# A change to a kernel

A Trainium2 kernel in Tile for eight cores. Each change is traced through the code before it is run; then its result is given, and at the end why.

## The inputs

From the reference program:

~~~python
kernel_name = 'mk_sandwich_d2_jaxref_r8_121982'
~~~

The reference program's inputs, by name, type and shape, before any split over the cores:

~~~text
L0_attn_X: bfloat16 [2, 1024, 128]
L0_attn_W_qkv: bfloat16 [128, 3072]
L0_attn_W_out: bfloat16 [1024, 128]
L0_ffn_norm_weight: bfloat16 [128]
L0_ffn_router_w: bfloat16 [8, 128]
L0_ffn_sw1: bfloat16 [128, 512]
L0_ffn_sb1: bfloat16 [512]
L0_ffn_sw2: bfloat16 [512, 128]
L0_ffn_sb2: bfloat16 [128]
L0_ffn_ew1: bfloat16 [8, 128, 512]
L0_ffn_eb1: bfloat16 [8, 512]
L0_ffn_ew2: bfloat16 [8, 512, 128]
L0_ffn_eb2: bfloat16 [8, 128]
L1_attn_Wq: bfloat16 [2048, 128]
L1_attn_Wk: bfloat16 [2048, 128]
L1_attn_Wv: bfloat16 [2048, 128]
L1_attn_Wo: bfloat16 [128, 2048]
L1_attn_lambda_q1: bfloat16 [8, 128]
L1_attn_lambda_k1: bfloat16 [8, 128]
L1_attn_lambda_q2: bfloat16 [8, 128]
L1_attn_lambda_k2: bfloat16 [8, 128]
L1_attn_rms_scale: bfloat16 [256]
L1_ffn_w1_w: bfloat16 [512, 128]
L1_ffn_w1_s: bfloat16 [512]
L1_ffn_w2_w: bfloat16 [512, 128]
L1_ffn_w2_s: bfloat16 [512]
L1_ffn_h1_w: bfloat16 [512, 512]
L1_ffn_h1_s: bfloat16 [512]
L1_ffn_h2_w: bfloat16 [512, 512]
L1_ffn_h2_s: bfloat16 [512]
L1_ffn_w3_w: bfloat16 [128, 512]
L1_ffn_w3_s: bfloat16 [128]
~~~

## The kernel

This version passes the check below. Parts that the changes do not touch are left out, as marked.

~~~python
import math
import concourse.bass as bass
from concourse import mybir
from concourse.masks import make_identity
AF = mybir.ActivationFunctionType
ALU = mybir.AluOpType
AX = mybir.AxisListType.X
ENG = mybir.EngineType
BF, F16, F32, I32, U32 = (
    mybir.dt.bfloat16,
    mybir.dt.float16,
    mybir.dt.float32,
    mybir.dt.int32,
    mybir.dt.uint32,
)
LAMBDA_INIT = 0.8 - 0.6 * math.exp(-0.3)
GROUPS = [list(range(8))]
SC0 = 0.125
SC1 = 1.0 / math.sqrt(128.0)
ACT_SET = (1, 4, 7)
L0_LIMIT = 68.0
L1_LIMIT = 78.0
F16_LIMIT = 3.0e7
def input_shard_spec():
    every = ("core_a", "core_b", "hbm")
    spec = {
        "L0_attn_W_qkv": (None, every),
        "L0_attn_W_out": (every, None),
        "L1_attn_Wo": (None, every),
    }
    for n in ("Wq", "Wk", "Wv", "lambda_q1", "lambda_k1", "lambda_q2", "lambda_k2"):
        spec["L1_attn_" + n] = (every, None)
    return spec
class Clock:
    def __init__(self):
        self.t = {"P": 0.0, "A": 0.0, "D": 0.0, "G": 0.0}
        self.w, self.r, self.by = {}, {}, {}
        self.mark = 0.0
        self.rate = 1.95
    def cost(self, e, name, out, ins, kw):
        n = out.free_size()
        wide = out.dtype == F32 or any(str(i.space).endswith("PSUM") for i in ins)
        if e == "P":
            l = kw.get("lhsT", ins[0])
            if l.dtype == F32:
                return 4.1 * n / self.rate + 60
            if l.shape[0] == 64:
                return 186.0
            return n / self.rate + (11 if n == 65 else 2)
        if e == "A":
            return 60 + 0.83 * n
        if e == "G":
            return 500.0 if n <= 64 else 150 + 1.1 * n
        n = max([n] + [i.free_size() for i in ins if not i.dtype == BF])
        return 70 + (1.05 if wide else 0.55) * n + 60 * sum(1 for i in ins if i.free_size() == 1)
    def see(self, e, name, a, kw):
        aps = [v for v in a if isinstance(v, bass.AP)]
        out = kw.get("out")
        if out is None:
            if not aps:
                return
            out, aps = aps[0], aps[1:]
        ins = aps + [v for k, v in kw.items() if isinstance(v, bass.AP) and k not in ("out", "accum_out")]
        outs = [out] + ([kw["accum_out"]] if kw.get("accum_out") is not None else [])
        t = self.t[e]
        for i in ins:
            t = max(t, self.w.get(i.name, 0.0) + LAG.get((self.by.get(i.name), e), 100))
        for o in outs:
            t = max(t, self.r.get(o.name, 0.0))
            if self.by.get(o.name) != e:
                t = max(t, self.w.get(o.name, 0.0))
        end = t + self.cost(e, name, out, ins, kw)
        self.t[e] = end
        lat = 120 if e == "P" else 0
        for i in ins:
            self.r[i.name] = max(self.r.get(i.name, 0.0), end)
        for o in outs:
            self.w[o.name] = max(self.w.get(o.name, 0.0), end + lat)
            self.by[o.name] = e
        self.mark = max(self.mark, end + lat)
class Engine:
    def __init__(self, clock, key, eng):
        self.c, self.k, self.e = clock, key, eng
    def __getattr__(self, name):
        f = getattr(self.e, name)
        def call(*a, **kw):
            r = f(*a, **kw)
            self.c.see(self.k, name, a, kw)
            return r
        return call
class Stream:
    def __init__(self, gen, prio, low=False):
        self.gen, self.prio, self.low, self.gate = gen, prio, low, 0.0
LAG = {("D", "D"): 125, ("D", "G"): 150, ("D", "P"): 130, ("D", "A"): 130, ("P", "P"): 0, ("A", "A"): 0, ("G", "G"): 0}
POLL = "poll"
GO = "go"
def kernel(tc, ins, outs):
    nc = tc.nc
    ck = Clock()
    V, S, G, T = Engine(ck, "D", nc.vector), Engine(ck, "A", nc.scalar), Engine(ck, "G", nc.gpsimd), Engine(ck, "P", nc.tensor)
    out = outs[0]
    with (
        tc.tile_pool(name="cst", bufs=1) as cst,
        tc.tile_pool(name="ps", bufs=1, space=bass.MemoryType.PSUM) as ps,
    ):
        cur = {}
        bank = {}
        def free_at(tag):
            n = bank.get(tag, [None])[0]
            return max(ck.w.get(n, 0.0), ck.r.get(n, 0.0))
        def ptile(tag, shape, dt=F32):
            n = 2 if tag == "S" else 1
            t = ps.tile(shape, dt, name="ps" + tag, tag=tag, bufs=n)
            q = bank.setdefault(tag, [])
            if len(q) == n:
                ck.r[t[:].name] = free_at(tag)
                q.pop(0)
            q.append(t[:].name)
            return t
        def wk(shape, dt, name, **kw):
            return cur["wk"].tile(shape, dt, name=name, **kw)
        def st(shape, dt, name, **kw):
            return cur["st"].tile(shape, dt, name=name, **kw)
        x = [cst.tile([128, 8, 128], BF, name="x%d" % b) for b in range(2)]
# ... lines 125 to 127 left out
        W = cst.tile([128, 384], BF, name="W")
        nc.scalar.dma_start(out=W[:], in_=ins["L0_attn_W_qkv"][:, :])
        Wo0 = cst.tile([128, 128], BF, name="Wo0")
# ... lines 131 to 133 left out
        rows = cst.tile([128, 128], BF, name="rows")
        G.memset(rows[:], 0.0)
        wq1 = cst.tile([128, 2, 128], BF, name="wq1")
        wk1 = cst.tile([128, 2, 128], BF, name="wk1")
        wv1 = cst.tile([128, 2, 128], BF, name="wv1")
        wo1 = cst.tile([128, 256], BF, name="wo1")
        def col(n):
            return ins[n].rearrange("(c p) -> c p", p=128)
# ... lines 142 to 163 left out
        ew1 = cst.tile([128, 9, 512], BF, name="ew1")
        ew2 = cst.tile([128, 9, 4, 128], BF, name="ew2")
        b2 = cst.tile([9, 128], BF, name="b2")
        w1n = cst.tile([128, 4, 128], BF, name="w1n")
        w2n = cst.tile([128, 4, 128], BF, name="w2n")
        h1n = cst.tile([128, 4, 512], BF, name="h1n")
        h2n = cst.tile([128, 4, 512], BF, name="h2n")
        w3n = cst.tile([128, 512], BF, name="w3n")
# ... lines 172 to 180 left out
        nc.sync.dma_start(out=h2n[:], in_=ins["L1_ffn_h2_w"].rearrange("(c p) f -> p c f", p=128))
        nc.sync.dma_start(out=w3n[:], in_=ins["L1_ffn_w3_w"][:, :])
        id32 = cst.tile([128, 128], F32, name="id32")
        make_identity(nc, id32[:])
        ones32 = cst.tile([128, 128], F32, name="ones32")
        G.memset(ones32[:], 1.0)
        bd = cst.tile([128, 128], F32, name="bd")
# ... lines 188 to 190 left out
        mhalf = cst.tile([128, 8], F32, name="mhalf")
        G.memset(mhalf[:], -0.5)
        onesb = cst.tile([128, 1], BF, name="onesb")
        G.memset(onesb[:], 1.0)
        iota = cst.tile([128, 8], F32, name="iota")
        for e in range(8):
            G.memset(iota[:, e : e + 1], float(e))
        cbt = [cst.tile([128, 9], F32, name="cbt%d" % r) for r in range(2)]
        for r in range(2):
            G.memset(cbt[r][:, 8:9], 1.0)
        idb = cst.tile([128, 128], BF, name="idb")
        idh = cst.tile([128, 128], F16, name="idh")
# ... lines 203 to 205 left out
        vec = cst.tile([128, 68], F32, name="vec")
        vecb = cst.tile([128, 36], BF, name="vecb")
        nb1 = cst.tile([128, 36], F32, name="nb1")
        gam = cst.tile([128, 1], F32, name="gam")
        gF = cst.tile([128, 1], F32, name="gF")
        cbias = cst.tile([9, 128], F32, name="cbias")
        fi = cst.tile([1, 1], I32, name="fi")
        w1T = cst.tile([128, 512], BF, name="w1T")
        w2T = cst.tile([128, 512], BF, name="w2T")
        h1T = cst.tile([128, 4, 512], BF, name="h1T")
        h2T = cst.tile([128, 4, 512], BF, name="h2T")
        w3T = cst.tile([128, 4, 128], BF, name="w3T")
        held = {}
        side_tags = ["A", "B"]
        timed = [False]
        slots = [False]
        def now():
            return ck.t["P"]
        def acq(*tags):
            while True:
                free = [t for t in tags if not held.get(t) and (not timed[0] or free_at(t) <= now() + 150)]
                if free:
                    t = min(free, key=free_at)
                    held[t] = True
                    return t
                yield POLL
        def rel(t):
            held[t] = False
        def run(g):
            while True:
                try:
                    next(g)
                except StopIteration as e:
                    return e.value
        side = []
        def add(gen, prio, low=False):
            side.append(Stream(gen, prio, low))
            side.sort(key=lambda x: x.prio)
        def pump(lo=-1, hi=99):
            for x in list(side):
# ... lines 246 to 254 left out
                if y is None:
                    x.gate = ck.mark
                elif y is POLL or y is GO:
                    x.gate = 0.0
                    if ck.mark == 0.0 and y is POLL:
                        continue
                else:
                    x.gate = ck.w.get(y[:].name, 0.0)
                return True
            return False
        def wait_for(cond):
            n = 0
            while not cond():
                if not pump():
                    ck.t["P"] += 50
                    n += 1
                    assert n < 20000, [(x.gen.gi_code.co_name, x.gate, now()) for x in side]
        def fill(end, slack, urgent=900):
            first = True
            while first or now() + 300 < end + slack:
                if pump():
                    first = False
                elif now() + 50 < end:
                    ck.t["P"] += 50
                else:
                    break
            while now() + 300 < end + urgent and pump(0, 1.5):
                pass
        def urgent(n, lo=0.0):
            for _ in range(n):
                if not pump(lo, 0.75):
                    break
        def evac(dst, src):
            if timed[0] and not slots[0] and ck.t["A"] < ck.t["D"] + 100:
                S.copy(dst, src)
            else:
                V.tensor_copy(dst, src)
        def exchange(dst, src, pattern, kind):
            with tc.collective(replica_groups=GROUPS, shared_outs=[dst[:]], sems=1) as cc:
                (recv,) = cc.sems
                inc = cc.remote_dma_broadcast_einops(dst[:], src, remote_sem=recv, **{kind: pattern})
                cc.wait_inc(recv, inc, acquire=[dst[:]])
            ck.t["G"] = max(ck.t["G"], ck.w.get(src.name, 0.0)) + 300
            ck.w[dst[:].name] = ck.t["G"] + 3300
        def network(safe):
            D0 = F32 if safe else F16
            D1 = F32 if safe else BF
            sfx = "s" if safe else "f"
            NW = 514 if safe else 520
            def guard():
# ... lines 305 to 320 left out
                m = wk([128, 128], F32, "gm", bufs=1)
                S.copy(m[:], pm[:, 0, :])
                f2 = wk([128, 2], F32, "f2")
                V.tensor_scalar(out=f2[:], in0=pf[:], scalar1=1e17, scalar2=1.0, op0=ALU.min, op1=ALU.max)
# ... lines 325 to 351 left out
            def alloc0(b):
                t = "s" if safe else "%d" % b
                hT[b] = st([128, 8, 128], D0, "hT", tag="hT" + t)
                KT[b] = st([128, 8, 128], D0, "KT", tag="KT" + t)
                QT[b] = st([128, 8, 128], D0, "QT", tag="QT" + t)
                Va[b] = st([128, 8, 2, 65], D0, "Va", tag="Va" + t)
                G.memset(Va[b][:, :, :, 64:65], 1.0)
            xc = [st([128, 128], F32, "xc", tag="xc%d" % b) for b in range(2)]
            mu = [st([128, 2], F32, "mu", tag="mu%d" % b) for b in range(2)]
            def scaled(o, i, g, eng):
                if safe:
                    V.tensor_copy(o, i)
                elif eng == "v":
                    V.tensor_scalar(out=o, in0=i, scalar1=g, scalar2=0.0, op0=ALU.mult, op1=ALU.add)
                else:
                    S.activation(o, i, AF.Copy, scale=g)
            def norm0(b, half, fast):
                sl = slice(4 * half, 4 * half + 4)
                cs = range(4 * half, 4 * half + 4)
                s6 = wk([128, 4, 6], F32, "s6")
                rs = wk([128, 4], F32, "rs0", bufs=2)
# ... lines 373 to 379 left out
                return rs
            def apply0(b, half, rs, act):
                h = wk([128, 4, 128], D0, "h0", tag="h0" + sfx, bufs=2)
                nm = wk([128, 4], F32, "nm0", bufs=2)
                sl = slice(4 * half, 4 * half + 4)
                if act:
                    V.scalar_tensor_tensor(out=nm[:], in0=mv0[b][:, sl, 0], scalar=-1.0, in1=rs[:], op0=ALU.mult, op1=ALU.mult)
                for i in range(4):
                    c = 4 * half + i
                    if act and i >= 2:
                        S.activation(h[:, i, :], x[b][:, c, :], AF.Identity, scale=rs[:, i : i + 1], bias=nm[:, i : i + 1])
                    else:
                        V.tensor_scalar(out=h[:, i, :], in0=x[b][:, c, :], scalar1=mv0[b][:, c, 0:1], scalar2=rs[:, i : i + 1], op0=ALU.subtract, op1=ALU.mult)
                return h
            def flip0(b, half, h, tag, eng):
                pt = ptile(tag, [128, 4, 128], D0)
                for i in range(4):
                    T.transpose(pt[:, i, :], h[:, i, :], ident[D0][:])
                o = hT[b][:, 4 * half : 4 * half + 4, :]
                if eng == "v":
                    V.tensor_copy(o, pt[:])
                else:
                    S.copy(o, pt[:])
            def proj(b, i, half, dst, g, tag, eng):
                pk = ptile(tag, [128, 4, 128])
                T.matmul(pk[:], lhsT=Wd[:, i:384:3], rhs=hT[b][:, 4 * half : 4 * half + 4, :], start=True, stop=True)
                scaled(dst[:, 4 * half : 4 * half + 4, :], pk[:], g, eng)
            def vproj(b, half, tag, eng):
                pk = ptile(tag, [128, 4, 128])
                for i in range(4):
                    T.matmul(pk[:, i, :], lhsT=hT[b][:, 4 * half + i, :], rhs=Wd[:, 2:384:3], start=True, stop=True)
                scaled(Va[b][:, 4 * half : 4 * half + 4, :, 0:64], pk[:].rearrange("p i (h d) -> p i h d", h=2), gF[:], eng)
            def own(b):
                V.tensor_copy(mu[b][:], mv0[b][:, bass.ds(pid, 1), :].rearrange("p a f -> p (a f)"))
                V.tensor_scalar(out=xc[b][:], in0=x[b][:, bass.ds(pid, 1), :].rearrange("p a f -> p (a f)"), scalar1=mu[b][:, 0:1], scalar2=0.0, op0=ALU.subtract, op1=ALU.add)
            def head(b):
                alloc0(b)
                gg = guard() if not safe else iter(())
                rs = [None, None]
                next(gg, None)
                rs[0] = norm0(b, 0, True)
                next(gg, None)
                rs[1] = norm0(b, 1, True)
                next(gg, None)
                h0 = apply0(b, 0, rs[0], not safe)
                next(gg, None)
                flip0(b, 0, h0, "A", "v")
                h1 = apply0(b, 1, rs[1], not safe)
                next(gg, None)
                proj(b, 1, 0, KT[b], gF[:], "O", "v")
                proj(b, 0, 0, QT[b], gam[:], "E", "s")
                flip0(b, 1, h1, "B", "v")
                proj(b, 1, 1, KT[b], gF[:], "A", "s")
                vproj(b, 0, "O", "v")
                vproj(b, 1, "E", "v")
            def head_late(b):
                alloc0(b)
                rs = [norm0(b, half, False) for half in range(2)]
                yield rs[0]
                for half in range(2):
                    h = apply0(b, half, rs[half], False)
                    yield
                    t = yield from acq(*side_tags)
                    flip0(b, half, h, t, "v")
                    rel(t)
                for half in range(2):
                    for i, dst, g in ((1, KT[b], gF), (0, QT[b], gam)):
                        yield hT[b]
                        t = yield from acq(*side_tags)
                        proj(b, i, half, dst, g[:], t, "v")
                        rel(t)
                    yield hT[b]
                    t = yield from acq(*side_tags)
                    vproj(b, half, t, "v")
                    rel(t)
                own(b)
            def safe_probs(score, scale):
                s = ptile("S", [128, 2, 512])
# ... lines 458 to 473 left out
            def send_tile(b):
                snd[b] = st([128, 8, 128], D0, "snd", tag="snds" if safe else "snd%d" % b)
            def normalize(Os):
                On = wk([128, 4, 128], D0, "On", tag="On" + sfx)
                rl = wk([128, 2, 4], F32, "rl0")
                for j in range(2):
                    V.reciprocal(rl[:, j, :], Os[j][:, :, 64])
                for j in range(2):
                    V.tensor_tensor(out=On[:, :, 64 * j : 64 * j + 64], in0=Os[j][:, :, 0:64], in1=rl[:, j, :].unsqueeze(2).to_broadcast([128, 4, 64]), op=ALU.mult)
                return On
            def post0(b, qh, On):
# ... lines 485 to 488 left out
                OT = wk([128, 4, 128], D0, "OT", tag="OT" + sfx)
# ... lines 490 to 503 left out
            def l0_safe(b):
                for qh in range(2):
                    Os = [ptile("OE"[j], [128, 4, 65]) for j in range(2)]
                    for j in range(2):
                        hs = slice(64 * j, 64 * j + 64)
                        for g in range(4):
                            pT = safe_probs(lambda s, n: T.matmul(s[:, n, :], lhsT=QT[b][hs, 4 * qh + g, :], rhs=KT[b][hs, 4 * n : 4 * n + 4, :], start=True, stop=True), SC0)
                            for c in range(8):
                                T.matmul(Os[j][:, g, :], lhsT=pT[:, c, :], rhs=Va[b][:, c, j, :], start=(c == 0), stop=(c == 7))
                    run(post0(b, qh, normalize(Os)))
            var = [None, None]
            def advance(b, o, eps, dt, name, into=None):
                def small(n, w=1):
                    return wk([128, w], F32, n, tag="%s%d" % (n, b), bufs=2)
# ... lines 518 to 564 left out
            def ffn0(b):
                yield rcv[b]
                while b and timed[0] and not free1[0]:
                    yield POLL
                t = yield from acq(*side_tags)
                pf = ptile(t, [128, 128])
# ... lines 571 to 585 left out
                cT = wk([9, 128], F32, "cT", tag="cT%d" % b, bufs=1)
                routed, turned = [False], [False]
                def router():
                    t = yield from acq(*side_tags)
# ... lines 590 to 617 left out
                    yield
                    t = yield from acq(*side_tags)
                    pc = ptile(t, [128, 128])
                    T.transpose(pc[0:9, :], cb[:], id32[:])
                    V.tensor_copy(cT[:], pc[0:9, :])
                    rel(t)
                    turned[0] = True
                if timed[0]:
                    add(router(), 0.45 + 0.2 * b)
                else:
                    yield from router()
                te = yield from acq("A", "B")
                eo = ptile(te, [128, 4, 128])
                hbs, acc = {}, [None]
                def ready_cb():
                    return turned[0] and (not timed[0] or "done" in cbdone)
                def w1(e):
                    t = yield from acq(*side_tags)
                    ph = ptile(t, [128, 4, 128])
                    for c in range(4):
                        T.matmul(ph[:, c, :], lhsT=ew1[:, e, c * 128 : (c + 1) * 128], rhs=nTb[:], start=True, stop=True)
                    hb = wk([128, 4, 128], BF, "hb", tag="hb%d" % (0 if not timed[0] else b), bufs=4)
                    if e in ACT_SET:
                        for c in range(4):
                            S.activation(hb[:, c, :], ph[:, c, :], AF.Relu, bias=vec[:, 4 * e + c : 4 * e + c + 1])
                    else:
                        V.tensor_tensor(out=hb[:], in0=ph[:], in1=nb1[:, 4 * e : 4 * e + 4].unsqueeze(2).to_broadcast([128, 4, 128]), op=ALU.max)
                    hbs[e] = hb
                    rel(t)
                def w2(e):
                    for c in range(4):
                        T.matmul(eo[:, e % 4, :], lhsT=hbs[e][:, c, :], rhs=ew2[:, e, c, :], start=(c == 0), stop=(c == 3 and e < 8))
                    if e == 8:
                        T.matmul(eo[:, 0, :], lhsT=cT[:], rhs=cbias[:], start=False, stop=True)
                def fold(e):
                    na = wk([128, 128], F32, "facc", tag="facc%d" % b, bufs=3)
                    if e == 0:
                        V.tensor_scalar(out=na[:], in0=eo[:, 0, :], scalar1=cb[:, 0:1], scalar2=0.0, op0=ALU.mult, op1=ALU.add)
                    else:
                        V.scalar_tensor_tensor(out=na[:], in0=eo[:, e % 4, :], scalar=cb[:, e : e + 1], in1=acc[0][:], op0=ALU.mult, op1=ALU.add)
                    acc[0] = na
                done = [0]
                def folds(n):
                    while routed[0] and done[0] < n:
                        fold(done[0])
                        done[0] += 1
                def out(e):
                    while done[0] <= e - 4:
                        folds(e - 3)
                        if done[0] <= e - 4:
                            yield POLL
                    yield hbs[e]
                    if e == 8:
                        while not ready_cb():
                            yield POLL
                    w2(e)
                    folds(e)
                for e in range(9):
                    yield from w1(e)
                    if e >= 2:
                        yield from out(e - 2)
                    else:
                        yield GO
                for e in (7, 8):
                    yield from out(e)
                yield
                folds(9)
                rel(te)
                h = advance(b, acc[0][:], 1e-5, D1, "h2", src1[b][:, 0:128])
                yield
                t = yield from acq(*side_tags)
                pt = ptile(t, [128, 128], D1)
                T.transpose(pt[:], h, ident[D1][:])
                V.tensor_copy(src1[b][:, 130:258], pt[:])
                rel(t)
                ag[b] = st([128, 8, 258], D1, "ag", tag="ags" if safe else "ag%d" % b)
                exchange(ag[b], src1[b][:], "R p f -> S p R f", "repeat")
                free1[0] = True
            Q1 = [[None] * 4, [None] * 4]
            cbdone = {}
            free1 = [False]
            prepped = [False]
            P = [{}, {}]
            com = {}
            def l1_q(b):
                for mq in range(4):
                    t = yield from acq(*side_tags)
                    pq = ptile(t, [128, 4, 128])
                    for i in range(4):
                        m = 4 * mq + i
                        T.matmul(pq[:, i, :], lhsT=com["t"][:, m // 2, (m % 2) * 128 : (m % 2) * 128 + 128], rhs=src1[b][:, 130:258], start=True, stop=True)
                    qt = st([128, 4, 128], D1, "q1", tag="q1%d%s" % (mq, "s" if safe else "%d" % b))
                    evac(qt[:], pq[:])
                    Q1[b][mq] = qt
                    rel(t)
            def l1_scores(i):
                b, o, c = i // 16, i // 8 % 2, i % 8
                s = ptile("S", [128, 2, 512])
                for j in range(2):
                    T.matmul(s[:, j, :], lhsT=ag[b][:, c, 130:258], rhs=Q1[b][2 * o + j][:], start=True, stop=True)
                return s
            def l1_exp(i, s):
                b, o, c = i // 16, i // 8 % 2, i % 8
                pt = cur["pp"].tile([128, 8, 128], BF, name="P", tag="P", bufs=20)
                S.activation(pt[:].rearrange("p a b -> p (a b)"), s[:].rearrange("p a b -> p (a b)"), AF.Exp, scale=SC1)
                P[b][o, c] = pt
            oacc = [None, None]
            def l1_values(b, o, done=None):
                Un = wk([128, 4, 128], D1, "Un", tag="Un" + sfx)
                for hh in range(4):
                    h = 4 * o + hh
                    tu = yield from (acq("O", "E") if slots[0] or safe else acq("O", "E", "A", "B"))
                    U = ptile(tu, [128, 2, 129])
                    for i in range(2):
                        if safe:
                            qm = Q1[b][h // 2][:, (2 * h + i) % 4, :]
                            pT = safe_probs(lambda s, n: [T.matmul(s[:, n, 128 * k : 128 * k + 128], lhsT=qm, rhs=ag[b][:, 4 * n + k, 130:258], start=True, stop=True) for k in range(4)], SC1)
                        for c in range(8):
                            l = pT[:, c, :] if safe else P[b][o, c][:, 2 * hh + i, :]
                            T.matmul(U[:, i, :], lhsT=l, rhs=ag[b][:, c, 0:129], start=(c == 0), stop=(c == 7))
                        if i == 0:
                            yield GO
                    rl = wk([128, 2], F32, "rl1")
                    V.reciprocal(rl[:], U[:, :, 128])
                    u2 = wk([128, 128], F32, "u2")
                    V.tensor_scalar(out=u2[:], in0=U[:, 1, 0:128], scalar1=rl[:, 1:2], scalar2=com["lam"][:, h : h + 1], op0=ALU.mult, op1=ALU.mult)
                    V.scalar_tensor_tensor(out=Un[:, hh, :], in0=U[:, 0, 0:128], scalar=rl[:, 0:1], in1=u2[:], op0=ALU.mult, op1=ALU.subtract)
                    rel(tu)
                    if hh % 2 and done is not None:
                        done(Un, hh // 2)
                    if hh < 3:
                        yield GO
                return Un
            def l1_project(b, o, Un, p):
                cm = com["t"]
                t = yield from acq(*side_tags)
                pt = ptile(t, [128, 2, 128], D1)
                for k in range(2):
                    T.transpose(pt[:, k, :], Un[:, 2 * p + k, :], ident[D1][:])
                UT = wk([128, 2, 128], D1, "UT", tag="UT" + sfx)
                V.tensor_copy(UT[:], pt[:])
                rel(t)
                yield
                t = yield from acq(*side_tags)
                pg = ptile(t, [128, 2, 256])
                for k in range(2):
                    T.matmul(pg[:, k, :], lhsT=UT[:, k, :], rhs=cm[:, 4 * o + 2 * p + k, 256:512], start=True, stop=True)
                ms = wk([128, 2], F32, "ms")
                tu = wk([128, 128], F32, "junk2", bufs=1)
                for k in range(2):
                    V.scalar_tensor_tensor(out=tu[:], in0=pg[:, k, 0:128], scalar=1.0 / 256.0, in1=Un[:, 2 * p + k, :], op0=ALU.mult, op1=ALU.mult, accum_out=ms[:, k : k + 1])
                me = wk([128, 2], F32, "me")
                V.tensor_scalar(out=me[:], in0=ms[:], scalar1=1e-5, scalar2=0.0, op0=ALU.add, op1=ALU.add)
                rr = wk([128, 2], F32, "rr")
                G.tensor_tensor(out=rr[:], in0=me[:], in1=mhalf[:, 0:2], op=ALU.pow)
                yield
                for k in range(2):
                    na = wk([128, 128], F32, "oacc%d" % b, tag="oacc%d" % b, bufs=2)
                    if oacc[b] is None:
                        V.tensor_scalar(out=na[:], in0=pg[:, k, 128:256], scalar1=rr[:, k : k + 1], scalar2=0.0, op0=ALU.mult, op1=ALU.add)
                    else:
                        V.scalar_tensor_tensor(out=na[:], in0=pg[:, k, 128:256], scalar=rr[:, k : k + 1], in1=oacc[b][:], op0=ALU.mult, op1=ALU.add)
                    oacc[b] = na
                rel(t)
            def ffn1_a(b):
                h3 = advance(b, oacc[b][:], 1e-5, BF, "h3")
                yield
                t = yield from acq(*side_tags)
                pt = ptile(t, [128, 128], BF)
                T.transpose(pt[:], h3, idb[:])
                h3T = wk([128, 128], BF, "h3T")
                V.tensor_copy(h3T[:], pt[:])
                rel(t)
                yield
                ta = yield from acq(*side_tags)
                pa = ptile(ta, [128, 4, 128])
                for c in range(4):
                    T.matmul(pa[:, c, :], lhsT=w1T[:, c * 128 : (c + 1) * 128], rhs=h3T[:], start=True, stop=True)
                tb = yield from acq(*side_tags)
                pc = ptile(tb, [128, 4, 128])
                for c in range(4):
                    T.matmul(pc[:, c, :], lhsT=w2T[:, c * 128 : (c + 1) * 128], rhs=h3T[:], start=True, stop=True)
                th = wk([128, 4, 128], F32, "th", bufs=1)
                S.activation(th[:], pa[:], AF.Tanh, scale=0.5)
                pm = wk([128, 4, 128], F32, "pm", bufs=1)
                V.tensor_scalar(out=pm[:], in0=pc[:], scalar1=0.5, scalar2=0.0, op0=ALU.mult, op1=ALU.add)
                V.tensor_tensor(out=pm[:], in0=pa[:], in1=pm[:], op=ALU.mult)
                rel(ta)
                rel(tb)
                yield
                hb = wk([128, 4, 128], BF, "hb1", tag="hb1%d" % b, bufs=1)
                for k in range(2):
                    V.scalar_tensor_tensor(out=hb[:, 2 * k : 2 * k + 2, :], in0=th[:, 2 * k : 2 * k + 2, :], scalar=1.0, in1=pm[:, 2 * k : 2 * k + 2, :], op0=ALU.add, op1=ALU.mult)
                return hb
            def ffn1_b(b, hb):
                for wT in (h1T, h2T):
                    t = yield from acq(*side_tags)
                    pa = ptile(t, [128, 4, 128])
                    nb = wk([128, 4, 128], BF, "hb2", tag="hb2%d" % b)
                    for ic in range(4):
                        for oc in range(4):
                            T.matmul(pa[:, oc, :], lhsT=wT[:, ic, oc * 128 : (oc + 1) * 128], rhs=hb[:, ic, :], start=(ic == 0 and oc == 0), stop=(ic == 3), skip_group_check=True)
                    for k in range(2):
                        S.activation(nb[:, 2 * k : 2 * k + 2, :], pa[:, 2 * k : 2 * k + 2, :], AF.Gelu)
                    hb = nb
                    rel(t)
                    yield
                t = yield from acq(*side_tags)
                po = ptile(t, [128, 128])
                for ic in range(4):
                    T.matmul(po[:], lhsT=hb[:, ic, :], rhs=w3T[:, ic, :], start=(ic == 0), stop=(ic == 3))
                x4 = advance(b, po[:], None, BF, "x4")
                rel(t)
                return x4
            def finish(b, x4):
                fin = wk([128, 8, 128], BF, "fin", tag="fin%d" % (0 if safe else b), bufs=1)
                exchange(fin, x4[:], "R p f -> S p R f", "repeat")
                nc.sync.dma_start(out=out[b].rearrange("(r p) f -> p r f", p=128), in_=fin[:])
# ... lines 836 to 889 left out
                    t = yield from acq(*side_tags)
                    pn = ptile(t, [128, 2, 128])
                    for m in range(2):
                        T.matmul(pn[:, m, :], lhsT=a[:, m, :], rhs=a[:, m, :], start=True, stop=True)
                    n1 = wk([128, 2, 128], BF, "N1", bufs=1)
                    V.tensor_copy(n1[:], pn[:])
                    rel(t)
                    yield
                    t = yield from acq(*side_tags)
                    pn2 = ptile(t, [128, 2, 128])
                    for m in range(2):
                        T.matmul(pn2[:, m, :], lhsT=n1[:, m, :], rhs=n1[:, m, :], start=True, stop=True)
                    n2 = wk([128, 2, 128], F32, "N2", bufs=1)
                    V.tensor_copy(n2[:], pn2[:])
                    rel(t)
                    rs = wk([128, 2], F32, "grs1")
                    n3 = wk([128, 128], F32, "N3", bufs=1)
                    for m in range(2):
                        V.scalar_tensor_tensor(out=n3[:], in0=n2[:, m, :], scalar=1.0, in1=n2[:, m, :], op0=ALU.mult, op1=ALU.mult, accum_out=rs[:, m : m + 1])
                    yield
                    t = yield from acq(*side_tags)
                    pt = ptile(t, [128, 2])
                    T.matmul(pt[:], lhsT=ones32[:], rhs=rs[:], start=True, stop=True)
                    g1 = wk([128, 2], F32, "g1")
                    lim = (L1_LIMIT / (128.0 * SC1)) ** 8
                    V.tensor_scalar(out=g1[:], in0=pt[:], scalar1=lim, scalar2=0.0, op0=ALU.is_lt, op1=ALU.add)
                    rel(t)
                    V.tensor_tensor(out=cs[:, 0:256].rearrange("p (a b) -> p a b", a=2), in0=a[:], in1=g1[:].unsqueeze(2).to_broadcast([128, 2, 128]), op=ALU.mult)
                    ok = wk([128, 1], F32, "ok")
                    V.tensor_tensor(out=ok[:], in0=gam[:], in1=g1[:, 0:1], op=ALU.mult)
                    V.tensor_tensor(out=tail[:, 1:2], in0=ok[:], in1=g1[:, 1:2], op=ALU.mult)
                    G.memset(cs[:, 516:520], 0.0)
                com["t"] = st([128, 8, NW], D1, "com")
                exchange(com["t"], cs[:], "R p f -> S p R f", "repeat")
                yield com["t"]
                lam = st([128, 8], F32, "lam")
                tails = com["t"][:, :, 512:514] if safe else com["t"][:, :, 512:516].bitcast(F32)
                V.tensor_copy(lam[:], tails[:, :, 0])
                com["lam"] = lam
                if not safe:
                    oks = wk([128, 8], F32, "oks")
                    V.tensor_copy(oks[:], tails[:, :, 1])
                    om = wk([128, 1], F32, "om")
                    V.tensor_reduce(out=om[:], in_=oks[:], axis=AX, op=ALU.min)
                    yield
                    t = yield from acq(*side_tags)
                    pt = ptile(t, [128, 2])
                    T.matmul(pt[0:1, 0:1], lhsT=om[:], rhs=ones32[:, 0:1], start=True, stop=True)
                    V.tensor_scalar(out=fi[:], in0=pt[0:1, 0:1], scalar1=127.5, scalar2=0.0, op0=ALU.is_lt, op1=ALU.add)
                    rel(t)
            def prep_vec():
                t = yield from acq(*side_tags)
                pv = ptile(t, [128, 128], BF)
                T.transpose(pv[:], rows[:], idb[:])
                V.tensor_copy(vec[:], pv[:, 0:68])
                V.tensor_copy(vecb[:], pv[:, 0:36])
                V.tensor_scalar(out=nb1[:], in0=vec[:, 0:36], scalar1=-1.0, scalar2=0.0, op0=ALU.mult, op1=ALU.add)
                rel(t)
                yield
            def prep_ffn0():
                z = wk([128, 36, 9], BF, "zb", bufs=1)
                G.memset(z[:], 0.0)
                es = [e for e in range(9) if e not in ACT_SET]
                for e in es:
                    G.tensor_copy(z[:, 4 * e : 4 * e + 4, e], vecb[:, 4 * e : 4 * e + 4])
                yield ew2
                t = yield from acq(*side_tags)
                pb = ptile(t, [128, 128])
                for e in es:
                    for c in range(4):
                        T.matmul(pb[0:9, :], lhsT=z[:, 4 * e + c, :], rhs=ew2[:, e, c, :], start=(e == es[0] and c == 0), stop=(e == es[-1] and c == 3))
                V.tensor_tensor(out=cbias[:], in0=pb[0:9, :], in1=b2[:], op=ALU.add)
                rel(t)
                cbdone["done"] = True
                return
                yield
            def prep_ffn1():
                dg = cur["st"].tile([128, 17, 128], BF, name="dg")
                for k in range(0, 17, 4):
                    yield
                    n = min(4, 17 - k)
                    V.tensor_tensor(out=dg[:, k : k + n, :], in0=idb[:].unsqueeze(1).to_broadcast([128, n, 128]), in1=vec[:, 45 + k : 45 + k + n].unsqueeze(2).to_broadcast([128, n, 128]), op=ALU.mult)
                yield w3n
                jobs = []
                for n, k0, dst in ((w1n, 0, w1T), (w2n, 4, w2T)):
                    jobs.append(([n[:, c, :] for c in range(4)], [k0 + c for c in range(4)], dst[:].rearrange("p (a b) -> p a b", a=4)))
                for n, k0, dst in ((h1n, 8, h1T), (h2n, 12, h2T)):
                    for oc in range(4):
                        jobs.append(([n[:, oc, 128 * c : 128 * c + 128] for c in range(4)], [k0 + oc] * 4, dst[:, :, oc * 128 : (oc + 1) * 128]))
                jobs.append(([w3n[:, 128 * c : 128 * c + 128] for c in range(4)], [16] * 4, w3T[:]))
                for blocks, ks, dst in jobs:
                    t = yield from acq(*side_tags)
                    pt = ptile(t, [128, 4, 128])
                    for c in range(4):
                        T.matmul(pt[:, c, :], lhsT=blocks[c], rhs=dg[:, ks[c], :], start=True, stop=True)
                    evac(dst, pt[:])
                    rel(t)
                    if dst is not jobs[-1][2]:
                        yield GO
                prepped[0] = True
            if safe:
                timed[0] = False
                side_tags[:] = ["A", "B", "E", "O"]
                for b in range(2):
                    run(head_late(b)) if b else (head(b), proj(b, 0, 1, QT[b], gam[:], "A", "v"), own(b))
                    l0_safe(b)
                    if b == 0:
                        run(prep_l1())
                    run(ffn0(b))
                    run(l1_q(b))
                    for o in range(2):
                        Un = run(l1_values(b, o))
                        for p in range(2):
                            run(l1_project(b, o, Un, p))
                    x4 = run(ffn1_b(b, run(ffn1_a(b))))
                    finish(b, x4)
                return
            timed[0] = True
            for t, at in ((x[0], 2.6), (W, 2.8), (Wo0, 2.9), (x[1], 3.5), (rows, 10), (wq1, 17), (wk1, 17.5), (wv1, 18), (wo1, 18.5), (ew2, 24), (b2, 25), (ew1, 27), (w1n, 28), (w2n, 28), (h1n, 28), (h2n, 28), (w3n, 28.5)):
                ck.w[t[:].name] = at * 1000.0
            def prep():
                yield rows
                yield from prep_vec()
                add(prep_ffn1(), 9, True)
                add(prep_l1(), 1.4)
            def tail_q0():
                t = yield from acq(*side_tags)
                proj(0, 0, 1, QT[0], gam[:], t, "v")
                rel(t)
                yield
                yield from head_late(1)
                ready1[0] = True
            ready1 = [False]
            def l0_scores(i):
                b, qh, c = i // 16, i // 8 % 2, i % 8
                s = ptile("S", [128, 2, 512])
                for j in range(2):
                    hs = slice(64 * j, 64 * j + 64)
                    T.matmul(s[:, j, :], lhsT=KT[b][hs, c, :], rhs=QT[b][hs, 4 * qh : 4 * qh + 4, :], start=True, stop=True)
                return s
            Os = [None]
            def l0_values(i):
                b, qh, c = i // 16, i // 8 % 2, i % 8
                if c == 0:
                    Os[0] = [ptile("OE"[j], [128, 4, 65]) for j in range(2)]
                for j in range(2):
                    for g in range(4):
                        T.matmul(Os[0][j][:, g, :], lhsT=P[0][i][:, j, g * 128 : (g + 1) * 128], rhs=Va[b][:, c, j, :], start=(c == 0 and g == 0), stop=(c == 7), skip_group_check=True)
                ck.t["P"] += 109
                if c == 7:
                    return normalize(Os[0])
            def post(i, On):
                b, qh = i // 16, i // 8 % 2
                yield On
                yield from post0(b, qh, On)
                if qh == 1:
                    add(ffn0(b), 0.5 + 0.2 * b)
            oct_done = [0]
            left = [4, 4]
            blocks = [0]
            tails = [0]
            def project(b, o, Un, p):
                yield Un
                yield from l1_project(b, o, Un, p)
                left[b] -= 1
            def values(b, o):
                yield from l1_values(b, o, lambda Un, p: add(project(b, o, Un, p), 1))
                oct_done[0] += 1
            def both(b):
                while left[b]:
                    yield POLL
                while b and not exps_done[0]:
                    yield POLL
                while not prepped[0]:
                    yield POLL
                hb = yield from ffn1_a(b)
                while not exps_done[0]:
                    yield POLL
                finish(b, (yield from ffn1_b(b, hb)))
            fins = [None, None]
            exps_done = [False]
            with tc.manual_schedule(engines={ENG.PE, ENG.Activation, ENG.DVE}):
                head(0)
                add(tail_q0(), 2)
                add(prep(), 3)
                own0 = [False]
                slots[0] = True
                ck.rate = 1.95
                ss = {0: l0_scores(0), 1: l0_scores(1)}
                for i in range(32):
                    if i == 0:
                        vnext = 0
                    pt = cur["pp"].tile([128, 2, 512], BF, name="P", tag="P", bufs=20)
                    S.activation(pt[:], ss.pop(i)[:], AF.Exp, scale=SC0)
                    print("EST0", i, ck.t["A"]-900)
                    P[0][i] = pt
                    end = ck.t["A"]
                    urgent(2)
                    while vnext < i and (vnext % 8 or vnext == 0 or vnext < i - 1):
                        On = l0_values(vnext)
                        if On is not None:
                            add(post(vnext, On), 0)
                        vnext += 1
                    if i == 5:
                        own(0)
                    if i == 14:
                        wait_for(lambda: ready1[0])
                    if i == 16:
                        add(prep_ffn0(), 8)
                    fill(end, 500)
                    if i + 2 < 32:
                        ss[i + 2] = l0_scores(i + 2)
                    urgent(3)
                On = l0_values(31)
                slots[0] = False
                ck.rate = 1.3
                add(post(31, On), 0)
                side_tags[:] = ["A", "O", "E", "B"]
                P[0].clear()
                wait_for(lambda: ag[0] is not None and com.get("lam") is not None)
                qd = [False, False]
                def queries(b):
                    yield from l1_q(b)
                    yield ag[b]
                    qd[b] = True
                add(queries(0), 0)
                wait_for(lambda: qd[0])
                slots[0] = True
                ck.rate = 1.95
                ss = {0: l1_scores(0), 1: l1_scores(1)}
                asked = False
                add(both(0), 0.8)
                add(both(1), 0.5)
                for i in range(32):
                    b, o, c = i // 16, i // 8 % 2, i % 8
                    if i == 6:
                        side_tags[:] = ["A", "B"]
                    if i >= 20:
                        wait_for(lambda: 8 * oct_done[0] > i - 20)
                    l1_exp(i, ss.pop(i))
                    print("EST1", i, ck.t["A"]-900)
                    end = ck.t["A"]
                    if c == 7:
                        add(values(b, o), 0)
                    if not asked and ag[1] is not None:
                        asked = True
                        add(queries(1), 0.6)
                    if i == 14:
                        while not qd[1]:
                            if not asked and ag[1] is not None:
                                asked = True
                                add(queries(1), 0.6)
                            wait_for(lambda: qd[1] or (not asked and ag[1] is not None))
                    urgent(2, 0.1)
                    pump(0, 0)
                    urgent(2, 0.1)
                    pump(0.76, 3.5)
                    fill(end, 200, 0)
                    if i + 2 < 32:
                        ss[i + 2] = l1_scores(i + 2)
                    urgent(2, 0.1)
                exps_done[0] = True
                slots[0] = False
                ck.rate = 1.3
                side_tags[:] = ["A", "O", "E", "B"]
                wait_for(lambda: not side)
        with (
            tc.tile_pool(name="fst", bufs=1) as cur["st"],
            tc.tile_pool(name="fwk", bufs=2) as cur["wk"],
            tc.tile_pool(name="fpp", bufs=1) as cur["pp"],
        ):
            network(False)
        held.clear()
        v = nc.values_load(fi[0:1, 0:1], min_val=0, max_val=1)
        with tc.If(v != 0):
            with (
                tc.tile_pool(name="sst", bufs=1) as cur["st"],
                tc.tile_pool(name="swk", bufs=1) as cur["wk"],
            ):
                network(True)
~~~

## The check

Each version is built for the chip and then run in the instruction-level simulator with its race detector on. The run must end, and the outputs must be finite and agree with the reference within bounds. A version can fail by a data race, a semaphore race, a deadlock, NaN or inf, wrong values, a read of memory that it has not written, or a refusal by the build. The simulator fills memory that was never written with NaN and refuses most reads of bytes that still belong to an earlier tile. Tile gives a tile its slot at its first write; tiles of one tag take their slots in the order in which the code first writes them, while other ready work may be reordered; a deadlock over slots is found when the kernel is built.

## Change 1, to the kernel above

~~~diff
--- before.py
+++ after.py
@@ -17,7 +17,7 @@
 GROUPS = [list(range(8))]
 SC0 = 0.125
 SC1 = 1.0 / math.sqrt(128.0)
-ACT_SET = (1, 4, 7)
+ACT_SET = (1, 3, 5, 7)
 L0_LIMIT = 68.0
 L1_LIMIT = 78.0
 F16_LIMIT = 3.0e7
@@ -697,6 +697,7 @@
             cbdone = {}
             free1 = [False]
             prepped = [False]
+            gap = [False]
             P = [{}, {}]
             com = {}
             def l1_q(b):
@@ -969,7 +970,8 @@
                     yield
                     n = min(4, 17 - k)
                     V.tensor_tensor(out=dg[:, k : k + n, :], in0=idb[:].unsqueeze(1).to_broadcast([128, n, 128]), in1=vec[:, 45 + k : 45 + k + n].unsqueeze(2).to_broadcast([128, n, 128]), op=ALU.mult)
-                yield w3n
+                while not gap[0]:
+                    yield POLL
                 jobs = []
                 for n, k0, dst in ((w1n, 0, w1T), (w2n, 4, w2T)):
                     jobs.append(([n[:, c, :] for c in range(4)], [k0 + c for c in range(4)], dst[:].rearrange("p (a b) -> p a b", a=4)))
@@ -982,7 +984,10 @@
                     pt = ptile(t, [128, 4, 128])
                     for c in range(4):
                         T.matmul(pt[:, c, :], lhsT=blocks[c], rhs=dg[:, ks[c], :], start=True, stop=True)
-                    evac(dst, pt[:])
+                    if slots[0]:
+                        V.tensor_copy(dst, pt[:])
+                    else:
+                        S.copy(dst, pt[:])
                     rel(t)
                     if dst is not jobs[-1][2]:
                         yield GO
@@ -1101,6 +1106,7 @@
                         ss[i + 2] = l0_scores(i + 2)
                     urgent(3)
                 On = l0_values(31)
+                gap[0] = True
                 slots[0] = False
                 ck.rate = 1.3
                 add(post(31, On), 0)
~~~

### Trace

1. Hunks in order.
 - `ACT_SET` goes from (1, 4, 7) to (1, 3, 5, 7). This touches `w1`, `hb`, `z`, `pb` and `cbias`.
 - `gap = [False]` is a new Python flag, made per call of `network`.
 - `prep_ffn1` polls `gap` where it had `yield w3n`.
 - Its `evac` becomes `V.tensor_copy` or `S.copy` by `slots[0]`, on side PSUM tags and `w1T`, `w2T`, `h1T`, `h2T`, `w3T`.
 - `gap[0] = True` follows `l0_values(31)`.

2. Does the expert algebra still match? For e outside the set, `ALU.max` with `nb1` gives max(p, -b), which is relu(p+b) - b. The missing b·W2 must come from `cbias`.
 - `es = [e for e in range(9) if e not in ACT_SET]` is now 0, 2, 4, 6, 8. Experts 3 and 5 leave the correction and 4 joins it.
 - In `w1`, e=3 uses bias columns `vec` 12..15 and e=5 uses 20..23. Both lie inside the 36 columns that `nb1` also takes from `vec`.
 - Each activation reads `ph[:, c, :]` in PSUM and writes bf16 `hb` in SBUF, a legal ScalarE pair.
 - Both users read the same constant, so the sums agree.

3. `prep_ffn0` run by hand: the first matmul is e=0, c=0 with start, a middle one is e=4, c=1 with neither flag, and the last is e=8, c=3 with stop. That is 20 matmuls in one group on `pb[0:9, :]`. `z` is memset whole before its columns are copied, so experts left out stay zero.
 In the safe network `cbias` is the `cst` tile from the fast run, built with the same set.

4. Could the removed `yield w3n` have been the wait for the weight DMAs? A yielded tile only sets `x.gate = ck.w.get(...)`, an estimate in the Python clock. The real DMA-to-matmul wait comes from Tile's tracking of `w1n` through `w3n`, so no machine wait went with that line.

5. Could polling `gap` trap the pump?
 - At k=16 the generator emits the last `dg` multiply and then yields POLL. Later polls emit nothing.
 - `if ck.mark == 0.0 and y is POLL: continue` moves on to other streams. The lines of `pump` that prepare the mark are left out.
 - Before the flag is set, the loop waits only for `ready1[0]` at i=14. `tail_q0` and `head_late(1)` set it, and neither reads `prepped` or the transformed weights.
 - `prep_ffn1` holds no tag while polling, because `acq` comes after it.

6. After `l0_values(31)` the flag is true.
 - `wait_for` for `ag[0]` pumps all priorities, as does `fill` in the second loop and the final `wait_for(lambda: not side)`.
 - There are 2 + 8 + 1 = 11 jobs. Each acquires, emits four matmuls and a copy, and releases with no yield between, so no job keeps a bank from another stream.
 - `both` polls `while not prepped[0]` before `ffn1_a`, so the transformed weights are written in program order before any reader.
 - `values` and `queries` do not wait for `prepped`, so the test on `oct_done` has no cycle through it. How `low` limits a stream is unseen.

7. Can the later jobs collide with the first layer's `O` and `E` banks? `side_tags` gains them only after `l0_values(31)` has called `normalize`, which emits the reads of both accumulators. `ptile` rotates the tag, and Tile makes the new tile wait for those reads. When `side_tags` shrinks at i=6, an older `acq` may still choose O or E, but `held` keeps `l1_values` off that tag.

8. Are the new copies legal? `pt` is fp32 [128, 4, 128], 2 KiB, one bank. Destinations are bf16 SBUF views of the same shape, for example `h1T[:, :, 128:256]` at oc=1. The Trainium skill's PSUM page lets both ScalarE and VectorE read PSUM. Each copy follows its matmuls in emission order, so in-order PE, ScalarE and VectorE queues form no cycle.

9. Do longer lifetimes or shifted estimates break a slot? `dg` has its own tag in `fst`, 17·128·2 = 4352 bytes, and is never reallocated. The jobs allocate no work tiles.
 Other streams may interleave differently. `Un` has two buffers and four uses, and its third must not precede the last `project` of the first. Those streams run at priority 1, ahead of 9, and the moved jobs hold nothing. No printed line shows an overrun, though the estimate is not fully traceable.

10. Weighing: no certain fault appears. The least settled matter is rotation of shared work tags under the altered emission order. The riskiest new access is the ScalarE write of the transformed weights, closed by `while not prepped[0]` together with Tile's dependency tracking. The forecast is that the version passes.

Verdict before the run: it passes the check (chance of passing: 83 in 100).

### Result

The version deadlocked.

~~~text
concourse.bass_interp.DeadlockException: Deadlock detected!
Tile th_2382 (needed by I-2383, InstActivation from kernel.py::87) is waiting for a slot of tag 'th' (without tag= or offset=, a tile's tag is its name) of pool 'fwk' (bufs=1); all of that tag's slots are held by th_2367.
Tile pm_2384 (needed by I-2385, InstTensorScalarPtr from kernel.py::87) is waiting for a slot of tag 'pm' (without tag= or offset=, a tile's tag is its name) of pool 'fwk' (bufs=1); all of that tag's slots are held by pm_2369.
If the tiles on a line above must be live at the same time, raise bufs= for their tag or give some of them another tag.
Core 0, ins I-2386, InstTensorTensor from kernel.py::87 deadlocked waiting for instruction I-2383, InstActivation from kernel.py::87 to complete in instruction I-2386
Core 0, ins I-2386, InstTensorTensor from kernel.py::87 deadlocked waiting for instruction I-2385, InstTensorScalarPtr from kernel.py::87 to complete in instruction I-2386
Core 0, ins I-2394, InstMatmult from kernel.py::87 deadlo
~~~

## Trying a fix

The message, cut at its end, says that `th_2382` and `pm_2384` wait for slots held by `th_2367` and `pm_2369`; both tags have `bufs=1`. In `ffn1_a` the first stream writes `th` and `pm`, then meets a bare `yield` before the multiplies into `hb1` that read them. After the product of the first `pm`, I-2371 by count, the numbers 2372 to 2381 fit exactly two PSUM tiles and eight matmuls of the other `both`. So its writes, I-2383 and I-2385, precede the first stream's reads, and VectorE, which runs in order here, blocks at I-2385. The added poll of `gap` sets `prepped` late, so that `both(0)` likely reaches `ffn1_a` only beside `both(1)`, after `exps_done`. A repair must emit the reads before another stream's writes. Dropping that `yield` does so without the 4096 bytes that separate tags would take. `junk2` has no later reader, and `hb1` and `hb2` are tagged by `b`.

~~~diff
--- before.py
+++ after.py
@@ -806,5 +806,4 @@
                 rel(ta)
                 rel(tb)
-                yield
                 hb = wk([128, 4, 128], BF, "hb1", tag="hb1%d" % b, bufs=1)
                 for k in range(2):
~~~

Each stream now emits the writes of `th` and `pm` and their last reads in one piece, so the second stream's slot waits point only backwards in the queues. No tile or byte is added, and `h3T` has two slots for two uses. The order of later pieces may shift. A shared work tag inside the left-out lines of `advance`, or a second fault behind the cut message, is the remaining risk, and a modest one. Chance of passing: 88 in 100.

The patched version passed the check.

The run confirms that the deadlock goes once no stream can be emitted between the writes of `th` and `pm` and their reads; the patched version was not run on a chip. It cures the fault, keeps the change and gives up only that gap for other streams. "A repair must emit the reads" is too strong: separate tags would also break the cycle, if their 4096 bytes fit. `UT`, two slots shared by the `project` streams, is likewise read after a `yield`.

## Why change 1 failed

The rule: on engines that keep the emitted order, a one-slot tile's last reader must not stand, on its own queue, behind the write of the next tile of that tag or behind anything that waits for that write. If it does, neither can run. This follows from the code and the message.

Before the change nothing printed in `both` ordered one batch's `ffn1_a` after the other's. Early preparation probably let batch 0 finish `ffn1_a` before `exps_done[0]` freed batch 1; only timing protected these lines.

On a chip. The build stops while the instructions are being ordered, so no program exists and nothing reaches a chip.

The trace in hindsight. Step 6 took `while not prepped[0]` as settling only that weights are written before they are read. It did not ask which streams the flag now holds together: both `both(0)` and `both(1)` stop there, and `exps_done[0]` can already be true when it opens.

Step 9 noted that the jobs allocate no work tiles and, of the shared work tags, traced only `Un`. It never visited `th` and `pm`, nor the `yield` between their writes and their reads, which the patched version removes. Those printed lines showed the possible overlap before the run, so step 9's "No printed line shows an overrun" was false. That it happens with these estimates also depends on `pump`, partly left out, so certainty was out of reach, but the suspicion was not.

Step 8's "form no cycle" holds for the new copies alone. Step 10's named riskiest access was the wrong one; its remark on work-tag rotation pointed the right way without naming a tag.

To carry over. When a change delays a flag that several generator streams poll, check which streams can now run together, and for each tag that they share, with fewer slots than the tiles they can hold live together, check whether a `yield` lies between a tile's write and its last read while another stream emits the same tag on manually ordered engines.
